# Layer-0 token scatter on the Pool queue: one scatter split into eight chained pieces, issued one half later and interleaved with the other Pool stages

A Trainium2 kernel in raw Bass, reviewed for correctness before it was run.

## The reference

~~~python
import numpy as np
import jax
import jax.numpy as jnp
def _softmax(x, axis=-1):
    return jax.nn.softmax(x, axis=axis)
def _gelu(x):
    return jax.nn.gelu(x, approximate=True)
def _silu(x):
    return jax.nn.silu(x)
def _sigmoid(x):
    return jax.nn.sigmoid(x)
def _layernorm(x, axis=-1, eps=1e-05):
    m = jnp.mean(x, axis=axis, keepdims=True)
    v = jnp.var(x, axis=axis, keepdims=True)
    return (x - m) / jnp.sqrt(v + eps)
def _scatter_add(tgt, idx, src, axis=0):
    return tgt.at[idx].add(src)
def _segment_sum(src, seg, n):
    return jax.ops.segment_sum(src, seg, n)
kernel_name = 'mk_xattn_ffn_d2_seqx_r4_3674b4'
def setup_inputs(seed: int=0):
    np.random.seed(seed)
    _w = jnp.asarray
    def _rec_inputs():
        import jax
        import jax.numpy as jnp
        _rk = jax.random.key(seed)
        x = -0.0002928 + 1 * jax.random.normal(jax.random.fold_in(_rk, 1), (32, 256, 256), jnp.float32)
        _lenS = 256 - jax.random.randint(jax.random.fold_in(_rk, 7), (32,), 0, max(1, 256 // 4) + 1, jnp.int32)
        _lenS2 = 120 - jax.random.randint(jax.random.fold_in(_rk, 8), (32,), 0, max(1, 120 // 4) + 1, jnp.int32)
        _ctx_1024P = jax.random.normal(jax.random.fold_in(_rk, 11), (32, 16, 256), jnp.float32)
        _ctx_1024c = jax.random.dirichlet(jax.random.fold_in(_rk, 511), 0.3 * jnp.ones((16,), jnp.float32), (32, 120))
        _ctx_1024t = jnp.einsum('bsk,bkd->bsd', _ctx_1024c, _ctx_1024P)
        _ctx_1024t = _ctx_1024t * jax.lax.rsqrt(jnp.mean(jnp.square(_ctx_1024t)) + 1e-12) * 0.953939
        ctx_1024 = -1.39393e-06 + 0.999914 * (_ctx_1024t + 0.3 * jax.random.normal(jax.random.fold_in(_rk, 611), (32, 120, 256), jnp.float32))
        _validS = jnp.arange(256)[None, :] < _lenS[:, None]
        _validS2 = jnp.arange(120)[None, :] < _lenS2[:, None]
        _causal = jnp.tril(jnp.ones((256, 256), dtype=bool))
        mask_BxS2_ik0 = jnp.where(jnp.broadcast_to(_validS2[:, :], (32, 120)), 0, 1).astype(jnp.int32)
        return (x, ctx_1024, mask_BxS2_ik0)
    x, ctx_1024, mask_BxS2_ik0 = _rec_inputs()
    def _L0_xattn_setup():
        import jax, jax.numpy as jnp
        import numpy as np
        DIM = 256
        NUM_HEADS = 16
        HEAD_DIM = DIM // NUM_HEADS
        SCALE = HEAD_DIM ** (-0.5)
        key = jax.random.key(seed)
        ks = jax.random.split(key, 8)
        B, QL, KL = (2, 512, 512)
        s = DIM ** (-0.5)
        return {'q': jax.random.normal(ks[0], (B, QL, DIM), jnp.float32), 'k': jax.random.normal(ks[1], (B, KL, DIM), jnp.float32), 'v': jax.random.normal(ks[2], (B, KL, DIM), jnp.float32), 'Wq': jax.random.normal(ks[3], (DIM, DIM), jnp.float32) * s, 'Wk': jax.random.normal(ks[4], (DIM, DIM), jnp.float32) * s, 'Wv': jax.random.normal(ks[5], (DIM, DIM), jnp.float32) * s, 'Wo': jax.random.normal(ks[6], (DIM, DIM), jnp.float32) * s, 'bo': jax.random.normal(ks[7], (DIM,), jnp.float32) * 0.02}
    _L0_xattn_all = _L0_xattn_setup()
    _L0_xattn_in = {k: v for k, v in _L0_xattn_all.items() if k in ('Wq', 'Wk', 'Wv', 'Wo', 'bo')}
    del _L0_xattn_all
    def _L0_ffn_setup():
        import jax, jax.numpy as jnp
        import numpy as np
        E = 16
        K = 4
        NG = 4
        TG = 2
        SCALE = 2.5
        NORM_TOPK = True
        H = 256
        I = 128
        SH_I = I * 2
        B, S = (2, 512)
        key = jax.random.key(seed)
        ks = jax.random.split(key, 9)
        def w(k, shape, fan_in):
            return jax.random.normal(k, shape, jnp.float32) * (1.0 / np.sqrt(fan_in))
        return {'hidden_states': jax.random.normal(ks[0], (B, S, H), jnp.float32), 'gate_w': w(ks[1], (E, H), H), 'gate_bias': jnp.zeros((E,), jnp.float32), 'Wg': w(ks[2], (E, I, H), H), 'Wu': w(ks[3], (E, I, H), H), 'Wd': w(ks[4], (E, H, I), I), 'Ws_g': w(ks[5], (SH_I, H), H), 'Ws_u': w(ks[6], (SH_I, H), H), 'Ws_d': w(ks[7], (H, SH_I), SH_I)}
    _L0_ffn_all = _L0_ffn_setup()
    _L0_ffn_in = {k: v for k, v in _L0_ffn_all.items() if k in ('gate_w', 'gate_bias', 'Wg', 'Wu', 'Wd', 'Ws_g', 'Ws_u', 'Ws_d')}
    del _L0_ffn_all
    def _L1_xattn_setup():
        import jax, jax.numpy as jnp
        import numpy as np
        B, LQ, LK, D = (4, 512, 512, 256)
        H = 16
        HD = D // H
        def _split_heads(x):
            b, l, _ = x.shape
            return x.reshape(b, l, H, HD).transpose(0, 2, 1, 3)
        key = jax.random.key(seed)
        ks = jax.random.split(key, 10)
        s = 0.02
        return {'hidden_states': jax.random.normal(ks[0], (B, LQ, D), jnp.float32), 'context': jax.random.normal(ks[1], (B, LK, D), jnp.float32), 'attention_mask': jax.random.randint(ks[2], (B, LK), 0, 2, jnp.int32), 'q_w': jax.random.normal(ks[3], (D, D), jnp.float32) * s, 'q_b': jnp.zeros((D,), jnp.float32), 'k_w': jax.random.normal(ks[4], (D, D), jnp.float32) * s, 'k_b': jnp.zeros((D,), jnp.float32), 'v_w': jax.random.normal(ks[5], (D, D), jnp.float32) * s, 'v_b': jnp.zeros((D,), jnp.float32)}
    _L1_xattn_all = _L1_xattn_setup()
    _L1_xattn_in = {k: v for k, v in _L1_xattn_all.items() if k in ('q_w', 'q_b', 'k_w', 'k_b', 'v_w', 'v_b')}
    del _L1_xattn_all
    def _L1_ffn_setup():
        import jax, jax.numpy as jnp
        import numpy as np
        B, S, D = (2, 512, 256)
        E, K, F = (16, 2, 128)
        FS = 256
        key = jax.random.key(seed)
        ks = jax.random.split(key, 8)
        def w(k, shape, fan_in):
            return jax.random.normal(k, shape, jnp.float32) / np.sqrt(fan_in).astype(np.float32)
        return {'x': jax.random.normal(ks[0], (B, S, D), jnp.float32), 'Wr': w(ks[1], (D, E), D), 'Wg': w(ks[2], (E, D, F), D), 'Wu': w(ks[3], (E, D, F), D), 'Wd': w(ks[4], (E, F, D), F), 'Sg': w(ks[5], (D, FS), D), 'Su': w(ks[6], (D, FS), D), 'Sd': w(ks[7], (FS, D), FS)}
    _L1_ffn_all = _L1_ffn_setup()
    _L1_ffn_in = {k: v for k, v in _L1_ffn_all.items() if k in ('Wr', 'Wg', 'Wu', 'Wd', 'Sg', 'Su', 'Sd')}
    del _L1_ffn_all
    return {'x': x, 'ctx_1024': ctx_1024, 'mask_BxS2_ik0': mask_BxS2_ik0, 'L0_xattn_Wq': _L0_xattn_in['Wq'], 'L0_xattn_Wk': _L0_xattn_in['Wk'], 'L0_xattn_Wv': _L0_xattn_in['Wv'], 'L0_xattn_Wo': _L0_xattn_in['Wo'], 'L0_xattn_bo': _L0_xattn_in['bo'], 'L0_ffn_gate_w': _L0_ffn_in['gate_w'], 'L0_ffn_gate_bias': _L0_ffn_in['gate_bias'], 'L0_ffn_Wg': _L0_ffn_in['Wg'], 'L0_ffn_Wu': _L0_ffn_in['Wu'], 'L0_ffn_Wd': _L0_ffn_in['Wd'], 'L0_ffn_Ws_g': _L0_ffn_in['Ws_g'], 'L0_ffn_Ws_u': _L0_ffn_in['Ws_u'], 'L0_ffn_Ws_d': _L0_ffn_in['Ws_d'], 'L1_xattn_q_w': _L1_xattn_in['q_w'], 'L1_xattn_q_b': _L1_xattn_in['q_b'], 'L1_xattn_k_w': _L1_xattn_in['k_w'], 'L1_xattn_k_b': _L1_xattn_in['k_b'], 'L1_xattn_v_w': _L1_xattn_in['v_w'], 'L1_xattn_v_b': _L1_xattn_in['v_b'], 'L1_ffn_Wr': _L1_ffn_in['Wr'], 'L1_ffn_Wg': _L1_ffn_in['Wg'], 'L1_ffn_Wu': _L1_ffn_in['Wu'], 'L1_ffn_Wd': _L1_ffn_in['Wd'], 'L1_ffn_Sg': _L1_ffn_in['Sg'], 'L1_ffn_Su': _L1_ffn_in['Su'], 'L1_ffn_Sd': _L1_ffn_in['Sd']}
def reference(x, ctx_1024, mask_BxS2_ik0, L0_xattn_Wq, L0_xattn_Wk, L0_xattn_Wv, L0_xattn_Wo, L0_xattn_bo, L0_ffn_gate_w, L0_ffn_gate_bias, L0_ffn_Wg, L0_ffn_Wu, L0_ffn_Wd, L0_ffn_Ws_g, L0_ffn_Ws_u, L0_ffn_Ws_d, L1_xattn_q_w, L1_xattn_q_b, L1_xattn_k_w, L1_xattn_k_b, L1_xattn_v_w, L1_xattn_v_b, L1_ffn_Wr, L1_ffn_Wg, L1_ffn_Wu, L1_ffn_Wd, L1_ffn_Sg, L1_ffn_Su, L1_ffn_Sd):
    import jax
    import jax.numpy as jnp
    def _L0_xattn_ref(q, k, v, Wq, Wk, Wv, Wo, bo):
        import jax, jax.numpy as jnp
        import numpy as np
        DIM = 256
        NUM_HEADS = 16
        HEAD_DIM = DIM // NUM_HEADS
        SCALE = HEAD_DIM ** (-0.5)
        B, QL, _ = q.shape
        KL = k.shape[1]
        qh = (q @ Wq.T).reshape(B, QL, NUM_HEADS, HEAD_DIM)
        kh = (k @ Wk.T).reshape(B, KL, NUM_HEADS, HEAD_DIM)
        vh = (v @ Wv.T).reshape(B, KL, NUM_HEADS, HEAD_DIM)
        attn = jnp.einsum('bnhc,bmhc->bhnm', qh, kh) * SCALE
        attn = jax.nn.softmax(attn, axis=-1)
        out = jnp.einsum('bhnm,bmhc->bnhc', attn, vh).reshape(B, QL, DIM)
        return out @ Wo.T + bo
    def _L0_ffn_ref(hidden_states, gate_w, gate_bias, Wg, Wu, Wd, Ws_g, Ws_u, Ws_d):
        import jax, jax.numpy as jnp
        import numpy as np
        E = 16
        K = 4
        NG = 4
        TG = 2
        SCALE = 2.5
        NORM_TOPK = True
        H = 256
        I = 128
        SH_I = I * 2
        B, S = (2, 512)
        x = hidden_states
        b, s, h = x.shape
        n = b * s
        xf = x.reshape(n, h)
        logits = xf @ gate_w.T
        scores = jax.nn.sigmoid(logits)
        sfc = scores + gate_bias
        epg = E // NG
        grp = sfc.reshape(n, NG, epg)
        g_scores = jax.lax.top_k(grp, 2)[0].sum(-1)
        _, gidx = jax.lax.top_k(g_scores, TG)
        gmask = jax.nn.one_hot(gidx, NG, dtype=sfc.dtype).sum(1)
        emask = jnp.repeat(gmask, epg, axis=1)
        masked = jnp.where(emask > 0, sfc, -jnp.inf)
        _, topk_idx = jax.lax.top_k(masked, K)
        topk_w = jnp.take_along_axis(scores, topk_idx, axis=1)
        if K > 1 and NORM_TOPK:
            topk_w = topk_w / (topk_w.sum(-1, keepdims=True) + 1e-20)
        topk_w = topk_w * SCALE
        cw = (jax.nn.one_hot(topk_idx, E, dtype=topk_w.dtype) * topk_w[..., None]).sum(1)
        hg = jnp.einsum('nh,eih->nei', xf, Wg)
        hu = jnp.einsum('nh,eih->nei', xf, Wu)
        act = jax.nn.silu(hg) * hu
        y = jnp.einsum('nei,ne,ehi->nh', act, cw, Wd)
        shared = jax.nn.silu(xf @ Ws_g.T) * (xf @ Ws_u.T) @ Ws_d.T
        y = y + shared
        return (x + y.reshape(b, s, h)).astype(hidden_states.dtype)
    def _L1_xattn_ref(hidden_states, context, attention_mask, q_w, q_b, k_w, k_b, v_w, v_b):
        import jax, jax.numpy as jnp
        import numpy as np
        B, LQ, LK, D = (4, 512, 512, 256)
        H = 16
        HD = D // H
        def _split_heads(x):
            b, l, _ = x.shape
            return x.reshape(b, l, H, HD).transpose(0, 2, 1, 3)
        q = _split_heads(hidden_states @ q_w.T + q_b)
        k = _split_heads(context @ k_w.T + k_b)
        v = _split_heads(context @ v_w.T + v_b)
        scores = jnp.einsum('bhqd,bhkd->bhqk', q, k) / jnp.sqrt(jnp.float32(HD))
        mask = (attention_mask > 0)[:, None, None, :]
        scores = jnp.where(mask, -jnp.inf, scores)
        probs = jax.nn.softmax(scores, axis=-1)
        ctx = jnp.einsum('bhqk,bhkd->bhqd', probs, v)
        ctx = ctx.transpose(0, 2, 1, 3).reshape(ctx.shape[0], ctx.shape[2], H * HD)
        return ctx
    def _L1_ffn_ref(x, Wr, Wg, Wu, Wd, Sg, Su, Sd):
        import jax, jax.numpy as jnp
        import numpy as np
        B, S, D = (2, 512, 256)
        E, K, F = (16, 2, 128)
        FS = 256
        b, s, d = x.shape
        T = b * s
        xf = x.reshape(T, d)
        shared = jax.nn.silu(xf @ Sg) * (xf @ Su) @ Sd
        probs = jax.nn.softmax(xf @ Wr, axis=-1)
        topk_p, topk_i = jax.lax.top_k(probs, K)
        n_exp = Wr.shape[1]
        cw = jnp.zeros((T, n_exp), x.dtype).at[jnp.arange(T)[:, None], topk_i].add(topk_p)
        def step(acc, ew):
            wg, wu, wd, c = ew
            y = jax.nn.silu(xf @ wg) * (xf @ wu) @ wd
            return (acc + y * c[:, None], None)
        routed, _ = jax.lax.scan(step, jnp.zeros_like(xf), (Wg, Wu, Wd, cw.T))
        return (routed + shared).reshape(b, s, d)
    x = x + _L0_xattn_ref(_layernorm(x, axis=-1), ctx_1024, ctx_1024, L0_xattn_Wq, L0_xattn_Wk, L0_xattn_Wv, L0_xattn_Wo, L0_xattn_bo)
    x = x + _L0_ffn_ref(_layernorm(x, axis=-1), L0_ffn_gate_w, L0_ffn_gate_bias, L0_ffn_Wg, L0_ffn_Wu, L0_ffn_Wd, L0_ffn_Ws_g, L0_ffn_Ws_u, L0_ffn_Ws_d)
    x = x + _L1_xattn_ref(_layernorm(x, axis=-1), ctx_1024, mask_BxS2_ik0, L1_xattn_q_w, L1_xattn_q_b, L1_xattn_k_w, L1_xattn_k_b, L1_xattn_v_w, L1_xattn_v_b)
    x = x + _L1_ffn_ref(_layernorm(x, axis=-1), L1_ffn_Wr, L1_ffn_Wg, L1_ffn_Wu, L1_ffn_Wd, L1_ffn_Sg, L1_ffn_Su, L1_ffn_Sd)
    return x
_drawn_inputs = setup_inputs
def setup_inputs(seed=0):
    import zlib
    import numpy as np
    out = dict(_drawn_inputs(seed))
    spreads = {'L0_ffn_gate_bias': (0.0, 0.1),
     'L1_xattn_q_b': (0.0, 0.8),
     'L1_xattn_k_b': (0.0, 0.8),
     'L1_xattn_v_b': (0.0, 0.1)}
    factors = {'L1_xattn_q_w': 8.0, 'L1_xattn_k_w': 8.0}
    for name, (base, spread) in spreads.items():
        noise = np.random.default_rng([zlib.crc32(name.encode()), seed]).standard_normal(out[name].shape)
        drawn = base * np.exp(spread * noise) if base else spread * noise
        out[name] = jnp.asarray(drawn.astype(out[name].dtype))
    for name, factor in factors.items():
        out[name] = (out[name] * factor).astype(out[name].dtype)
    return out
~~~

## The kernel before

This version passed the check below.

Parts that the change does not touch are left out, as marked.

~~~python
from contextlib import ExitStack
import concourse.bass as bass
import numpy as np
from concourse import mybir
ALU = mybir.AluOpType
ACT = mybir.ActivationFunctionType
AX = mybir.AxisListType
F32 = mybir.dt.float32
BF16 = mybir.dt.bfloat16
U32 = mybir.dt.uint32
I32 = mybir.dt.int32
P = 128
B, LQ, D = 32, 256, 256
LK = 120
H, HD = 16, 16
HP = 32
MSK = HD
SUM = HD
MAXROW = HD + 1
QT = LQ // P
DC = D // P
G = P // HP
HT = H // G
E, F = 16, 128
NG = 4
TOPK = (4, 2)
NTOK = B * LQ
REG = NTOK + P
NT = tuple(NTOK * k // P + E for k in TOPK)
NTMAX = 3 * P
XROWS = E * REG + E * P
SCALE = HD ** -0.5
EPS = 1e-5
BIG = 1e30
ROUTED_SCALE = 2.5
NIT = B // 2
C_ID, C_TRI, C_ONE = 0, P, 2 * P
C_IOTA = C_ONE + P
C_EBASE = C_IOTA + E
C_LOW = C_EBASE + E
C_J128 = C_LOW + E * E
C_T = C_J128 + 64
C_MH = C_T + 3
C_SEL = C_MH + 2
C_PAIR = C_SEL + HT
NCONST = C_PAIR + 2
PER = {
    "ld": (32, 48), "ga": (0, 128), "yidx": (0, 1), "var1": (1, 1), "rstd1": (1, 1), "xn1": (1, 1),
    "var2": (1, 1), "rstd2": (1, 1), "xn2": (1, 1), "xT1_ps": (1, 1), "xT1": (1, 1), "xT2_ps": (1, 1),
    "xT2": (1, 1), "K_ps": (1, 1), "V_ps": (1, 1), "Q_ps": (2, 2), "KB": (1, 1), "V": (1, 1),
    "Q": (2, 2), "S": (2, 2), "mx": (2, 2), "MT": (1, 1), "QM": (1, 1), "ST": (2, 2), "Pr": (2, 2),
    "OT_ps": (1, 1), "OT": (1, 1), "O_ps": (1, 1), "O": (1, 1), "OnT_ps": (1, 0),
    "OnT": (1, 0), "Wo": (1, 0), "xb": (1, 1), "x1": (1, 0), "lg": (1, 1), "GU": (2, 2),
    "nm": (0, 1), "th": (1, 1), "TH": (1, 1), "HS": (1, 1), "SH": (1, 1), "base": (1, 1), "aff": (1, 0),
    "st": (16, 16), "mask": (1, 1), "rank": (1, 1), "slots": (1, 1), "sc": (128, 64),
    "c_ln": (3, 8), "c_at": (5, 5), "c_ff": (1, 2), "c_rt": (26, 13),
}
ORDER = {
    "PE0": "PV:b S0:a OX:b T2:c S1:a OT2:b G:c MT:a Wo:b ST0:a U:c KV:n ST1:a T1:n SH:c Q0:n "
           "rank:c Q1:n",
    "ACT0": "OT:b xnT2:c OnT:b th:c xn1:n exp0:a TH:c xn2:b V:n aff:b xnT1:n KB:n exp1:a Q0:n "
           "Q1:n",
    "DVE0": "max0:a out:b ln1:n max1:a QM:a shift1:n x1:b shift2:b HS:c choose:c weigh:c "
           "place:c base:c",
    "Pool0": "rstd1:n xb:n rstd2:b scatter:c",
    "SP0": "load:n store:c",
    "PE1": "PV:b S0:a T2:c OX:b G:c KV:n S1:a U:c T1:n MT:a Q0:n ST0:a SH:c ST1:a rank:c Q1:n",
    "ACT1": "OT:b xnT2:c th:c V:n xn1:n TH:c xnT1:n KB:n exp0:a exp1:a Q0:n Q1:n xn2:b",
    "DVE1": "max0:a out:b ln1:n nm:c shift1:n max1:a QM:a HS:c choose:c weigh:c x1:b place:c "
           "base:c shift2:b",
    "Pool1": "rstd1:n xb:n gather:m rstd2:b scatter:c",
    "SP1": "load:n store:c",
}
def run_halves(e, engine, stages, lead=True):
    def half(u, s):
        at_role = {"a": (u, s), "b": (u, 0) if s else (u - 1, 1), "c": (u - 1, s),
                   "n": (u + 1, 0) if s else (u, 1), "m": (u + 1, s)}
        for name, role in (w.split(":") for w in ORDER[engine].split()):
            v, vs = at_role[role]
            if name in stages and not (isinstance(v, int) and not 0 <= v < NIT):
                stages[name](v, vs)
    if lead:
        half(-1, 0)
        half(-1, 1)
    half(0, 0)
    half(0, 1)
    half(1, 0)
    with e.Fori(1, NIT - 2) as u:
        half(u, 1)
        half(u + 1, 0)
    half(NIT - 2, 1)
    half(NIT - 1, 0)
    half(NIT - 1, 1)
    half(NIT, 0)
    half(NIT, 1)
def consts():
    c = np.zeros((P, NCONST), np.float32)
    c[:, C_ID:C_ID + P] = np.eye(P)
    c[:, C_TRI:C_TRI + P] = np.triu(np.ones((P, P)), 1)
    c[:, C_ONE:C_ONE + P] = 1.0
    c[:, C_IOTA:C_IOTA + E] = np.arange(E)
    c[:, C_EBASE:C_EBASE + E] = np.arange(E) * REG
    c[:, C_LOW:C_LOW + E * E] = np.tril(np.ones((E, E))).reshape(-1)
    c[:, C_J128:C_J128 + 64] = np.arange(64) * P
    c[:, C_T:C_T + 3] = np.arange(3)[None] * P + np.arange(P)[:, None]
    c[:, C_MH:C_MH + 2] = -0.5
    for i in range(HT):
        c[MAXROW + i::HP, C_SEL + i] = -1.0
    for j in range(G):
        c[j * HP:(j + 1) * HP, C_PAIR + j % 2] = 1.0
    return c
def bc(ap, axis, n):
    a = ap.unsqueeze(axis)
    shape = list(a.shape)
    shape[axis] = n
    return a.broadcast_to(shape)
def build(nc, a, out):
    ctx = ExitStack()
    def sb(name, shape, dt=F32):
        return ctx.enter_context(nc.sbuf_tensor(name, shape, dt))
    def sem(name):
        return ctx.enter_context(nc.semaphore(name))
    with ctx:
        ps = ctx.enter_context(nc.psum_tensor("ps", [P, 8, 512], F32))
        xsort = nc.dram_tensor("xsort", [XROWS, D], F32).ap()
        ysort = nc.dram_tensor("ysort", [NT[0] * P, D], F32).ap()
        based = nc.dram_tensor("based", [B, P, QT, D], F32).ap()
        mrowd = nc.dram_tensor("mrowd", [B, LK], F32).ap()
        tabd = [nc.dram_tensor(f"tabd{L}", [2, NTMAX], I32).ap() for L in range(2)]
        cst = sb("cst", [P, NCONST])
        tri16 = sb("tri16", [P, 2 * P], BF16)
        gw = [sb(f"gw{L}", [P, DC, E]) for L in range(2)]
        gbias = sb("gbias", [P, E])
        bo_bc = sb("bo_bc", [P, D])
        bv_bc = sb("bv_bc", [P, D])
        bq = [sb(f"bq{L}", [P, HT]) for L in range(2)]
        kaug = sb("kaug", [1, P])
        kb = sb("kb", [P, HT])
        kbias = [[sb(f"kbias{L}{h}", [P, HT]) for h in range(2)] for L in range(2)]
        wq = sb("wq", [P, DC, HT * P])
        wk = sb("wk", [P, DC, HT * P])
# ... lines 142 to 153 left out
        X = [sb(f"X{s}", [P, QT, D]) for s in range(2)]
        XB = [sb(f"XB{s}", [P, QT, D]) for s in range(2)]
        XL = [sb(f"XL{s}", [P, QT, D]) for s in range(2)]
        XO = [sb(f"XO{s}", [P, QT, D]) for s in range(2)]
        ctxT = [sb(f"ctxT{s}", [P, DC, LK]) for s in range(2)]
        xn = [sb(f"xn{s}", [P, QT, D]) for s in range(2)]
        xn2 = [sb(f"xn2{s}", [P, QT, D]) for s in range(2)]
        xnT = [sb(f"xnT{s}", [P, DC, LQ]) for s in range(2)]
        Q = [sb(f"Q{s}", [P, HT, LQ]) for s in range(2)]
        KB = [sb(f"KB{s}", [P, HT, 2, LK]) for s in range(2)]
        V = [sb(f"V{s}", [LK, H, HP]) for s in range(2)]
        W = [sb(f"W{s}", [P, H, LQ]) for s in range(2)]
        O = sb("O", [P, QT, D])
        mxp = sb("mxp", [P, P * QT])
        OTb = [W[s][:, 0:4, :] for s in range(2)]
        TH = [W[s][:, 4:6, :] for s in range(2)]
        HG = [W[s][:, 6:8, :] for s in range(2)]
        HU = [W[s][:, 8:10, :] for s in range(2)]
# ... lines 172 to 176 left out
        is_e = sb("is_e", [P, B, QT * 4])
        xidx = [sb(f"xidx{s}", [P, QT * 4], U32) for s in range(2)]
        st6, mv, ve, rstd, nmr = (
            [[sb(f"{n}{k}{s}", shape) for s in range(2)] for k in range(2)]
# ... lines 181 to 221 left out
        kb_s = sem("kb_s")
        def at(n, L, u, k=None):
            per = PER[n][L]
            return (NIT * PER[n][0] if L else 0) + per * u + (per if k is None else k)
        def end_phase(e, n):
            e.drain().then_inc(phase, 1)
            e.wait_ge(phase, 5 * n)
        def cc(o, n, rows=P):
            return cst[0:rows, o:o + n]
        def apart(e):
            e.nop(nofuse=True)
        def ended(n, s):
            return at(n, 1, NIT - 1)
        def ago3(u, s):
            return (u - 1, 0) if s else (u - 2, 1)
        ident = cc(C_ID, P)
        NSMALL = 16 * 16
        NSMALL1 = 16 * 5
        def run_steps(e, L, step, fours=1, prefetch=None):
            t0, last = NT[0] // 4 * L, NT[L] // 4
            def four(w, regs, steps, ahead=False):
                n4 = (w - t0) * 4
                c2 = [2 * w + i for i in range(-1, 3)]
                if regs:
                    c2 = [e.snap(c) for c in c2]
                for r in range(steps):
                    step(n4 + r, r, w, c2)
                    if r == 1 and ahead:
                        prefetch(n4 + 4)
            four(t0, False, 4)
            four(t0 + 1, False, 4)
            with e.Fori(t0 + 2, t0 + last, fours) as w:
                for k in range(fours):
                    four(e.snap(w + k), True, 4, ahead=bool(prefetch) and k < fours - 1)
            four(t0 + last, False, 4)
        def tile(k, r, w, c2):
            m = r - k
# ... lines 259 to 261 left out
        def _(e):
# ... lines 263 to 269 left out
            def wait(n, s, v):
                e.wait_ge(sig[n, s], v)
                apart(e)
            def load(L, u, s):
                b = u * 2 + s
                if not (isinstance(u, int) and L == 0 and u == 0):
                    wait("xn1", s, at("xn1", L, u, 0))
                    if L == 0:
                        wait("xb", s, at("xb", L, u, 0))
                    wait("V_ps", s, at("V_ps", L, u, 0))
                src = a["x"] if L == 0 else based
                e.dma_start(XB[s][:], src[bass.ds(b, 1)].rearrange("o p t d -> (o p) t d")
                            ).then_inc(sig["ld", s], 16)
                e.dma_start(ctxT[s][:], a["ctxT"][bass.ds(b, 1)].rearrange("o p c k -> (o p) c k")
                            ).then_inc(sig["ld", s], 16)
                if L == 1:
                    e.dma_start(mrow[s][:], mrowd[bass.ds(b, 1), :]).then_inc(sig["ld", s], 16)
            def load_first(L):
                load(L, 0, 0)
# ... lines 289 to 298 left out
            def attention_phase(L):
                def store(u, s):
                    wait("base", s, at("base", L, u))
                    e.dma_start(based[bass.ds(u * 2 + s, 1)].rearrange("o p t d -> (o p) t d"), XO[s][:]
                                ).then_inc(sig["st", s], 16)
                def load_next(u, s):
                    load(L, u, s)
                    if isinstance(u, int) and (u, s) == (1, 0):
                        load_exp(L)
                run_halves(e, f"SP{L}", {"load": load_next, "store": store}, lead=False)
                for s in range(2):
                    e.wait_ge(sig["st", s], at("st", L, NIT - 1))
            def tables(L):
                e.wait_ge(tb_s, TBN * L + TBN)
# ... lines 313 to 326 left out
            def expert_phase(L):
                t0 = NT[0] // 4 * L
                def load(r, row):
                    e.dma_start(xt[r], xsort[bass.ds(row, P), :]).then_inc(xl[r], 16)
                def store(n, pair, c):
                    for h in range(2):
                        e.wait_ge(eY[h], c)
                    apart(e)
                    e.dma_start(ysort[bass.ds(n * P, 2 * P), :].rearrange("(t p) d -> p t d", p=P),
                                yt4[:, 2 * pair:2 * pair + 2, :]).then_inc(yst[pair], 16)
                def rows(n):
                    e.load(row_regs, row_tab[0:1, bass.ds(n, 4)])
                    return [e.snap(x, min_val=0, max_val=XROWS - P) for x in row_regs]
                def four(w, regs):
# ... lines 341 to 345 left out
                    for r in range(4):
                        e.wait_ge(eT_ps[r % 2], c2[2 + r // 2])
                        apart(e)
                        load(r, row[r])
                        if r % 2 == 1 and regs:
                            store(n - 5 + r, r // 2, c2[r // 2])
                row = rows(0)
                for r in range(4):
                    load(r, row[r])
                four(t0, False)
                with e.Fori(t0 + 1, t0 + NT[L] // 4 - 1) as w:
                    four(e.snap(w), True)
                for pair in range(4):
                    store(NT[L] - 8 + 2 * pair, pair % 2, 2 * (t0 + NT[L] // 4) - 3 + pair)
                for pair in range(2):
                    e.wait_ge(yst[pair], 16 * (t0 + NT[L] // 4))
            e.wait_ge(zero_ok, 1)
            e.dma_start(xsort[E * REG:XROWS, :].rearrange("(n p) d -> p n d", p=P), bc(zero[:], 1, E)
                        ).then_inc(zfill, 16)
            e.wait_ge(init, 5)
            e.dma_start(mrowd, mask_f[:]).then_inc(mrow_st, 16)
            attention_phase(0)
            tables(0)
            end_phase(e, 1)
            expert_phase(0)
            end_phase(e, 2)
            e.wait_ge(mrow_st, 16)
            load_first(1)
            attention_phase(1)
            tables(1)
            end_phase(e, 3)
            expert_phase(1)
            end_phase(e, 4)
            with e.Fori(0, NIT) as u:
                for s in range(2):
                    e.wait_ge(sig["st", s], ended("st", s) + u * 16)
                    apart(e)
                    e.dma_start(X[s][:], based[bass.ds(u * 2 + s, 1)].rearrange("o p t d -> (o p) t d")
                                ).then_inc(sig["ld", s], 16)
                for s in range(2):
                    e.wait_ge(fin[s], u + 1)
                    apart(e)
                    e.dma_start(out[bass.ds(u * 2 + s, 1)].rearrange("o p t d -> (o p) t d"), X[s][:]
                                ).then_inc(sig["st", s], 16)
            for s in range(2):
                e.wait_ge(sig["st", s], ended("st", s) + NIT * 16)
        @block.gpsimd
        def _(e):
            e.memset(zero[:], 0.0).then_inc(zero_ok, 1)
            for s in range(2):
                e.memset(V[s][:], 0.0).then_inc(init, 1)
                e.wait_ge(init, s + 1)
            e.memset(rows_of[:], 0.0)
            e.memset(meta[:], 0.0).then_inc(init, 1)
            e.wait_ge(w_small, NSMALL)
            def scatter(L, s):
                for t in range(QT):
                    for k in range(TOPK[L]):
                        e.indirect_dma_start(
                            out=xsort, in_=xn2[s][:, t, :], in_offset=None,
                            out_offset=bass.IndirectOffsetOnAxis(
                                ap=xidx[s][:, t * 4 + k:t * 4 + k + 1], axis=0),
                        ).then_inc(sig["sc", s], 16)
            steps = [0]
            def link(ins):
                steps[0] += 1
                ins.then_inc(rows_s, 1)
                e.wait_ge(rows_s, steps[0])
            def all_rows():
                rows = rows_of[:, 0:B, :]
                link(e.tensor_copy(rows, meta[:, 0:B, 1, :]))
                for x in range(E):
                    link(e.tensor_scalar(is_e[:], meta[:, 0:B, 2, :], float(x), delta[:, x:x + 1],
                                         ALU.is_equal, ALU.mult))
                    link(e.tensor_tensor(rows, rows, is_e[:], ALU.add))
            def find_rows(s, u, k):
                e.tensor_copy(yidx[s][:], rows_of[:, bass.ds(u * 2 + s, 1), :].rearrange("p o t -> p (o t)")
                              ).then_inc(sig["yidx", s], 1)
                e.wait_ge(sig["yidx", s], k + 1)
                apart(e)
            def gather(L, s, tiles):
                for t in tiles:
                    for k in range(TOPK[L]):
                        e.indirect_dma_start(
                            out=ygath[s][:, t * 4 + k, :], out_offset=None, in_=ysort,
                            in_offset=bass.IndirectOffsetOnAxis(
                                ap=yidx[s][:, t * 4 + k:t * 4 + k + 1], axis=0),
                        ).then_inc(sig["ga", s], 16)
            def attention_phase(L):
                def rstds(u, s, k):
                    e.wait_ge(sig[f"var{k}", s], at(f"var{k}", L, u))
                    e.tensor_tensor(rstd[k - 1][s][:], ve[k - 1][s][:], cc(C_MH, 2), ALU.pow
                                    ).then_inc(sig[f"rstd{k}", s], 1)
                def add_bias(u, s):
                    if L == 0:
                        e.wait_ge(sig["ld", s], at("ld", L, u))
                        e.wait_ge(sig["x1", s], at("x1", L, u, 0))
                        e.tensor_tensor(XL[s][:], XB[s][:], bc(bo_bc[:], 1, QT), ALU.add
                                        ).then_inc(sig["xb", s], 1)
                    else:
                        e.wait_ge(sig["xn1", s], at("xn1", L, u))
                        e.tensor_tensor(XL[s][:], XL[s][:], bc(bv_bc[:], 1, QT), ALU.add
                                        ).then_inc(sig["xb", s], 1)
                def scatter_rows(u, s):
                    e.wait_ge(sig["slots", s], at("slots", L, u))
                    apart(e)
                    scatter(L, s)
                def gather_rows(u, s):
                    e.wait_ge(sig["var1", s], at("var1", L, u, 0))
                    find_rows(s, u, u)
                    gather(0, s, range(QT))
                stages = {"rstd1": lambda u, s: rstds(u, s, 1), "rstd2": lambda u, s: rstds(u, s, 2),
                          "scatter": scatter_rows}
                stages["xb"] = add_bias
                if L == 1:
                    stages["gather"] = gather_rows
                run_halves(e, f"Pool{L}", stages)
                for s in range(2):
                    e.wait_ge(sig["sc", s], at("sc", L, NIT - 1))
            for L in range(2):
                attention_phase(L)
                end_phase(e, 2 * L + 1)
                if L == 0:
                    for dst, src in ((wk, "wk1"), (wq, "wq1"), (wv, "wv1"), (wsgu, "wsgu1"), (wsd, "wsd1")):
                        e.dma_start(dst[:], a[src]).then_inc(w_small1, 16)
                all_rows()
                end_phase(e, 2 * L + 2)
            for s in range(2):
                find_rows(s, 0, NIT)
                gather(1, s, range(QT))
            with e.Fori(1, NIT) as u:
                for s in range(2):
                    e.wait_ge(fin[s], u)
                    find_rows(s, u, NIT + u)
                    gather(1, s, range(QT))
        @block.scalar
        def _(e):
            count_regs = [e.alloc_register(f"count{r}") for r in range(4)]
            def fill_up(L):
                e.wait_ge(tb_s, TBN * L + 1)
                apart(e)
                for x in range(0, E, 4):
                    e.load(count_regs, cnti[0:1, x:x + 4])
                    for r in range(4):
                        c = e.snap(count_regs[r], min_val=0, max_val=NTOK)
                        e.dma_start(xsort[bass.ds(c + (x + r) * REG, P), :], zero[:]).then_inc(zfill, 16)
                e.wait_ge(zfill, 16 + 16 * E * (L + 1))
            def attention_phase(L):
                e.wait_ge(w_small, NSMALL)
                e.wait_ge(kb_s, 2)
                def copy_xT1(u, s):
                    e.wait_ge(sig["xT1_ps", s], at("xT1_ps", L, u))
                    e.activation(xnT[s][:], ps[:, 4 * s + 1, :].rearrange("p (c q) -> p c q", c=DC),
                                 ACT.Copy).then_inc(sig["xT1", s], 1)
                def copy_xT2(u, s):
                    e.wait_ge(sig["xT2_ps", s], at("xT2_ps", L, u))
                    e.activation(xT2[1 - s], ps[:, 4 * (1 - s) + 2, :].rearrange("p (c q) -> p c q", c=DC),
                                 ACT.Copy).then_inc(sig["xT2", s], 1)
                def keys(u, s):
                    e.wait_ge(sig["K_ps", s], at("K_ps", L, u))
                    for i in range(HT):
                        for h in range(2):
# ... lines 508 to 510 left out
                    ins.then_inc(sig["KB", s], 1)
                def queries(u, s, half):
                    e.wait_ge(sig["Q_ps", s], at("Q_ps", L, u, half + 1))
                    if L == 0:
                        ins = e.activation(Q[s][:, 2 * half:2 * half + 2, :],
                                           ps[:, 4 * s + 1 - half, :].rearrange("p (i q) -> p i q", i=2),
                                           ACT.Copy)
                    else:
                        for i in range(2 * half, 2 * half + 2):
                            ins = e.activation(
                                Q[s][:, i, :], ps[:, 4 * s + 1 - half, i % 2 * LQ:(i % 2 + 1) * LQ],
                                ACT.Identity, bias=bq[L][:, i:i + 1])
                    ins.then_inc(sig["Q", s], 1)
# ... lines 524 to 539 left out
                def logits(u, s):
                    lg = ps[:, 4 * (1 - s) + 3, 0:QT * E].rearrange("p (t e) -> p t e", t=QT)
                    e.wait_ge(sig["lg", s], at("lg", L, u))
                    if L == 0:
                        e.activation(th[s][:], lg, ACT.Tanh, scale=0.5).then_inc(sig["th", s], 1)
                    else:
                        e.wait_ge(sig["nm", s], at("nm", L, u))
                        for t in range(QT):
# ... lines 548 to 558 left out
                def normalise(u, s, k):
                    c, x, dst = (("c_ln", XB if L == 0 else XL, xn), ("c_at", X, xn2))[k - 1]
                    if k == 2:
                        e.wait_ge(sig["sc", s], at("sc", L, u, 0))
                    e.wait_ge(sig[c, s], at(c, L, u))
                    for t in range(QT):
# ... lines 565 to 567 left out
                def with_normalised(u, s):
# ... lines 569 to 573 left out
                    ins.then_inc(sig["aff", s], 1)
                stages = {"aff": with_normalised, "xn1": lambda u, s: normalise(u, s, 1), "xn2": lambda u, s: normalise(u, s, 2),
                          "OT": outputs_T, "xnT1": copy_xT1, "KB": keys, "V": values,
                          "xnT2": copy_xT2, "th": logits, "TH": gates,
                          "Q0": lambda u, s: queries(u, s, 0), "Q1": lambda u, s: queries(u, s, 1),
                          "exp0": lambda u, s: exps(u, s, 0), "exp1": lambda u, s: exps(u, s, 1)}
                if L == 0:
                    stages["OnT"] = outputs_nT
                else:
                    del stages["aff"]
                run_halves(e, f"ACT{L}", stages)
            def expert_phase(L):
                def step(n, r, w, c2):
# ... lines 587 to 604 left out
        def _(e):
# ... lines 606 to 610 left out
            def link_apart(ins, c, s, L, u):
                link(ins, c, s, L, u)
                apart(e)
            for s in range(2):
                e.memset(rt[s][:], -BIG)
# ... lines 616 to 626 left out
            for L in range(2):
                for h in range(2):
                    ins = e.tensor_scalar(kbias[L][h][:], kb[:] if L else cc(C_SEL, HT),
                                          cst[:, C_PAIR + h:C_PAIR + h + 1], None, ALU.mult)
            ins.then_inc(kb_s, 1)
            def combine(s, src, acc, lk, K):
                for k in range(K):
                    for t in range(QT):
                        c = t * 4 + k
                        ins = e.scalar_tensor_tensor(out=acc[s][:, t, :], in0=ygath[s][:, c, :],
                                                     scalar=mg[s][:, 0, c:c + 1],
                                                     in1=(acc if k else src)[s][:, t, :],
                                                     op0=ALU.mult, op1=ALU.add)
                        if t == QT - 1 and k < K - 1:
                            lk(ins)
                return ins
            def attention_phase(L):
                xin = XB if L == 0 else XL
                def stats(c, u, s, x, k):
                    for t in range(QT):
# ... lines 647 to 650 left out
                    link(ins, c, s, L, u)
                    e.tensor_scalar(ve[k - 1][s][:], mv[k - 1][s][:, :, 1], EPS, None, ALU.add
                                    ).then_inc(sig[f"var{k}", s], 1)
                def shift(c, u, s, k):
# ... lines 655 to 657 left out
                def ln1(u, s):
                    count["c_ln", s] = 0
                    lk = lambda i: link(i, "c_ln", s, L, u)
                    e.wait_ge(sig["ld", s], at("ld", L, u))
                    if L == 1:
                        e.wait_ge(sig["ga", s], at("ga", L, u))
                        lk(e.tensor_copy(mg[s][:], meta[:, bass.ds(u * 2 + s, 1)].rearrange("p o k t -> p (o k) t")))
                        lk(combine(s, XB, XL, lk, TOPK[0]))
                    stats("c_ln", u, s, xin, 1)
                def shift1(u, s):
# ... lines 668 to 683 left out
                def outputs(u, s):
# ... lines 685 to 690 left out
                    if L == 0:
                        ins.then_inc(sig["O", s], 1)
                    else:
                        link(ins, "c_at", s, L, u)
                        e.wait_ge(sig["xb", s], at("xb", L, u))
                        e.tensor_tensor(X[s][:], XL[s][:], O[:], ALU.add).then_inc(sig["O", s], 1)
                def x1(u, s):
                    if L == 0:
                        e.wait_ge(sig["Wo", s], at("Wo", L, u))
                        e.wait_ge(sig["xb", s], at("xb", L, u))
                        e.tensor_tensor(X[s][:], ps[:, 4 * s + 1, :].rearrange("p (t d) -> p t d", t=QT),
                                        XL[s][:], ALU.add).then_inc(sig["x1", s], 1)
                        e.wait_ge(sig["x1", s], at("x1", L, u))
                    else:
                        e.wait_ge(sig["O", s], at("O", L, u))
                    stats("c_at", u, s, X, 2)
                def shift2(u, s):
                    shift("c_at", u, s, 2)
                    if L == 0:
                        link(e.tensor_scalar(rstd_1[s][:], rstd[1][s][:], 1.0, None, ALU.add), "c_at", s, L, u)
                    assert count["c_at", s] == PER["c_at"][L], count
                def greatest_logit(u, s):
                    e.wait_ge(sig["lg", s], at("lg", L, u))
                    apart(e)
                    count["c_ff", s] = 0
                    for t in range(QT):
# ... lines 717 to 719 left out
                    e.tensor_scalar(rt[s][:, 0:2],
                                    rt[s][:, 16:32].rearrange("p (t m) -> p t m", t=2)[:, :, 0],
                                    -1.0, None, ALU.mult).then_inc(sig["nm", s], 1)
                def hidden(u, s):
                    if L == 0:
# ... lines 725 to 735 left out
                def base(u, s):
                    e.wait_ge(sig["SH", s], at("SH", L, u))
                    if L == 0:
                        e.wait_ge(sig["aff", s], at("aff", L, u))
                    else:
                        e.wait_ge(sig["st", s], at("st", L, u, 0))
                    sh = ps[:, 4 * (1 - s) + 2, :].rearrange("p (t d) -> p t d", t=QT)
                    e.tensor_tensor(XO[s][:], sh, (XO if L == 0 else X)[s][:], ALU.add).then_inc(sig["base", s], 1)
                def choose(u, s):
                    count["c_rt", s] = 0
                    e.wait_ge(sig["th", s], at("th", L, u))
                    choose_experts(L, u, s)
                def place(u, s):
                    place_rows(L, u, s)
                    assert count["c_rt", s] == PER["c_rt"][L], count
                stages = {
                    "out": outputs, "x1": x1, "shift2": shift2, "HS": hidden,
                    "ln1": ln1, "choose": choose, "weigh": lambda u, s: weigh_experts(L, u, s),
                    "shift1": shift1, "base": base, "place": place,
                }
                for r in range(2):
                    stages[f"max{r}"] = lambda u, s, r=r: maxima(u, s, r)
                stages["QM"] = lower
                if L == 1:
                    stages["nm"] = greatest_logit
                run_halves(e, f"DVE{L}", stages)
            def choose_experts(L, u, s):
                K = TOPK[L]
                r = rt[s]
                lk = lambda i: link(i, "c_rt", s, L, u)
                lka = lambda i: link_apart(i, "c_rt", s, L, u)
                tv = r[:, 32:48].rearrange("p (t m) -> p t m", t=QT)
                oh = r[:, 256:256 + QT * 4 * E].rearrange("p (t k e) -> p t k e", t=QT, k=4)[:, :, 0:K, :]
# ... lines 769 to 771 left out
                if L == 0:
                    sc = r[:, 48:80].rearrange("p (t e) -> p t e", t=QT)
                    sfc = r[:, 80:112].rearrange("p (t e) -> p t e", t=QT)
                    lk(e.tensor_scalar(sc, th[s][:], 0.5, 0.5, ALU.mult, ALU.add))
                    lk(e.tensor_tensor(sfc, sc, bc(gbias[:], 1, QT), ALU.add))
                    g4 = r[:, 80:112].rearrange("p (g m) -> p g m", m=4)
                    pr = r[:, 112:160].rearrange("p (g m) -> p g m", m=6)
# ... lines 779 to 799 left out
                    mk = r[:, 220:252].rearrange("p (t e) -> p t e", t=QT)
                else:
                    sc = r[:, 48:80].rearrange("p (t e) -> p t e", t=QT)
                    lk(e.tensor_reduce(r[:, 4:6], th[s][:], AX.X, ALU.add))
                    lk(e.reciprocal(r[:, 6:8], r[:, 4:6]))
                    lka(e.tensor_tensor(sc, th[s][:], bc(r[:, 6:8], 2, E), ALU.mult))
                    mk = sc
                for t in range(QT):
                    ins = e.max(tv[:, t, :], mk[:, t, :])
# ... lines 809 to 817 left out
            def weigh_experts(L, u, s):
                K = TOPK[L]
                r = rt[s]
                lk = lambda i: link(i, "c_rt", s, L, u)
                tv = r[:, 32:48].rearrange("p (t m) -> p t m", t=QT)
                oh = r[:, 256:256 + QT * 4 * E].rearrange("p (t k e) -> p t k e", t=QT, k=4)[:, :, 0:K, :]
                tmp = r[:, 384:384 + QT * 4 * E].rearrange("p (t k e) -> p t k e", t=QT, k=4)[:, :, 0:K, :]
                wk_ = mt[s][:, 0, :].rearrange("p (t k) -> p t k", t=QT)[:, :, 0:K]
                sc = r[:, 48:80].rearrange("p (t e) -> p t e", t=QT)
                if L == 0:
                    lk(e.tensor_tensor(tmp, oh, bc(sc, 2, K), ALU.mult))
# ... lines 829 to 836 left out
            def place_rows(L, u, s):
                K = TOPK[L]
# ... lines 839 to 855 left out
                e.tensor_copy(xidx[s][:].rearrange("p (t k) -> p t k", t=QT)[:, :, 0:K], sk_
                              ).then_inc(sig["slots", s], 1)
            def tables(L):
                n = [TBN * L]
# ... lines 860 to 915 left out
            with e.Fori(0, NIT) as u:
# ... lines 917 to 923 left out
                for s in range(2):
                    e.wait_ge(sig["ld", s], ended("ld", s) + 16 * (u + 1))
                    e.wait_ge(sig["ga", s], ended("ga", s) + 64 * (u + 1))
                    lkf(s)(e.tensor_copy(mg[s][:], meta[:, bass.ds(u * 2 + s, 1)].rearrange("p o k t -> p (o k) t")))
                    combine(s, X, X, lkf(s), TOPK[1]).then_inc(fin[s], 1)
                assert num[0] == C1N, num
        @block.tensor
        def _(e):
            expert_regs = [[e.alloc_register(f"expert{k}{r}") for r in range(8)] for k in range(2)]
            def attention_phase(L):
# ... lines 934 to 947 left out
                def KV(u, s):
# ... lines 949 to 965 left out
                    mm.then_inc(sig["V_ps", s], 1)
                def project_q(u, s, half):
                    if half == 0:
                        e.wait_ge(sig["xT1", s], at("xT1", L, u))
# ... lines 970 to 977 left out
                def S(u, s, r):
                    if r == 0:
                        e.wait_ge(sig["Q", s], at("Q", L, u))
                        v, vs = ago3(u, s)
                        if not (isinstance(v, int) and v < 0):
                            e.wait_ge(sig["base", vs], at("base", L, v))
                            e.wait_ge(sig["slots", vs], at("slots", L, v))
                    else:
                        e.wait_ge(sig["mx", s], at("mx", L, u, 1))
# ... lines 987 to 1044 left out
                def T2(u, s):
                    e.wait_ge(sig["xn2", s], at("xn2", L, u))
                    transpose_x(4 * (1 - s) + 2, xn2[s]).then_inc(sig["xT2_ps", s], 1)
                def logits_gate(u, s):
                    e.wait_ge(sig["xT2", s], at("xT2", L, u))
# ... lines 1050 to 1055 left out
                    products(u, s, 0)
                def products(u, s, half):
                    if half == 1:
                        e.wait_ge(sig["th", s], at("th", L, u))
# ... lines 1060 to 1096 left out
            def expert_phase(L):
# ... lines 1098 to 1105 left out
                def step(n, r, w, c2):
# ... lines 1107 to 1118 left out
                    if not (edge and n < 4):
# ... lines 1120 to 1122 left out
                        e.matmul(ps[:, 6 + h, 0:D], hT[h], wd[:, bass.ds(x * D, D)],
                                 start=True, stop=True).then_inc(eD[h], 1)
                    if not (edge and n >= NT[L]):
                        e.wait_ge(xl[r], 16 * w + 16)
# ... lines 1127 to 1141 left out
TBN = 16
# ... lines 1143 to 1185 left out
def kernel(**inputs):
# ... lines 1187 to 1190 left out
    a = {k[3:]: nc.dram_tensor(k, v.shape, mybir.dt.from_np(v.dtype), kind="ExternalInput").ap()
         for k, v in arrays.items()}
    out = nc.dram_tensor("out_x", (B, P, QT, D), F32, kind="ExternalOutput").ap()
# ... lines 1194 to 1198 left out
~~~

## The change

In layer 0 each half-step used to issue all eight indirect scatters of a token tile as one burst at the end of the Pool half. The new version makes each scatter its own stage, `sc0` to `sc7`, and delays the set by one half through a new role `d`. Each piece waits for the one before it, and `rstd1`, `rstd2` and `xb` are placed among or after the pieces, so that small Pool operations are not queued behind a long run of descriptor generation. An extra trailing half drains the last item, and layer 1 keeps its single burst.

~~~diff
--- before.py
+++ after.py
@@ -61,20 +61,21 @@
     "ACT0": "OT:b xnT2:c OnT:b th:c xn1:n exp0:a TH:c xn2:b V:n aff:b xnT1:n KB:n exp1:a Q0:n "
            "Q1:n",
     "DVE0": "max0:a out:b ln1:n max1:a QM:a shift1:n x1:b shift2:b HS:c choose:c weigh:c "
            "place:c base:c",
-    "Pool0": "rstd1:n xb:n rstd2:b scatter:c",
+    "Pool0": "sc0:d sc1:d sc2:d sc3:d sc4:d rstd1:n sc5:d sc6:d sc7:d rstd2:b xb:n",
     "SP0": "load:n store:c",
     "PE1": "PV:b S0:a T2:c OX:b G:c KV:n S1:a U:c T1:n MT:a Q0:n ST0:a SH:c ST1:a rank:c Q1:n",
     "ACT1": "OT:b xnT2:c th:c V:n xn1:n TH:c xnT1:n KB:n exp0:a exp1:a Q0:n Q1:n xn2:b",
     "DVE1": "max0:a out:b ln1:n nm:c shift1:n max1:a QM:a HS:c choose:c weigh:c x1:b place:c "
            "base:c shift2:b",
     "Pool1": "rstd1:n xb:n gather:m rstd2:b scatter:c",
     "SP1": "load:n store:c",
 }
-def run_halves(e, engine, stages, lead=True):
+def run_halves(e, engine, stages, lead=True, tail=False):
     def half(u, s):
         at_role = {"a": (u, s), "b": (u, 0) if s else (u - 1, 1), "c": (u - 1, s),
+                   "d": (u - 1, 0) if s else (u - 2, 1),
                    "n": (u + 1, 0) if s else (u, 1), "m": (u + 1, s)}
         for name, role in (w.split(":") for w in ORDER[engine].split()):
             v, vs = at_role[role]
             if name in stages and not (isinstance(v, int) and not 0 <= v < NIT):
@@ -92,8 +93,10 @@
     half(NIT - 1, 0)
     half(NIT - 1, 1)
     half(NIT, 0)
     half(NIT, 1)
+    if tail:
+        half(NIT + 1, 0)
 def consts():
     c = np.zeros((P, NCONST), np.float32)
     c[:, C_ID:C_ID + P] = np.eye(P)
     c[:, C_TRI:C_TRI + P] = np.triu(np.ones((P, P)), 1)
@@ -397,16 +400,14 @@
                 e.wait_ge(init, s + 1)
             e.memset(rows_of[:], 0.0)
             e.memset(meta[:], 0.0).then_inc(init, 1)
             e.wait_ge(w_small, NSMALL)
-            def scatter(L, s):
-                for t in range(QT):
-                    for k in range(TOPK[L]):
-                        e.indirect_dma_start(
-                            out=xsort, in_=xn2[s][:, t, :], in_offset=None,
-                            out_offset=bass.IndirectOffsetOnAxis(
-                                ap=xidx[s][:, t * 4 + k:t * 4 + k + 1], axis=0),
-                        ).then_inc(sig["sc", s], 16)
+            def scatter_one(s, t, k):
+                e.indirect_dma_start(
+                    out=xsort, in_=xn2[s][:, t, :], in_offset=None,
+                    out_offset=bass.IndirectOffsetOnAxis(
+                        ap=xidx[s][:, t * 4 + k:t * 4 + k + 1], axis=0),
+                ).then_inc(sig["sc", s], 16)
             steps = [0]
             def link(ins):
                 steps[0] += 1
                 ins.then_inc(rows_s, 1)
@@ -448,9 +449,18 @@
                                         ).then_inc(sig["xb", s], 1)
                 def scatter_rows(u, s):
                     e.wait_ge(sig["slots", s], at("slots", L, u))
                     apart(e)
-                    scatter(L, s)
+                    for t in range(QT):
+                        for k in range(TOPK[L]):
+                            scatter_one(s, t, k)
+                def scatter_piece(u, s, m):
+                    if m == 0:
+                        e.wait_ge(sig["slots", s], at("slots", L, u))
+                    else:
+                        e.wait_ge(sig["sc", s], at("sc", L, u, 16 * m))
+                    apart(e)
+                    scatter_one(s, m // 4, m % 4)
                 def gather_rows(u, s):
                     e.wait_ge(sig["var1", s], at("var1", L, u, 0))
                     find_rows(s, u, u)
                     gather(0, s, range(QT))
@@ -458,9 +468,12 @@
                           "scatter": scatter_rows}
                 stages["xb"] = add_bias
                 if L == 1:
                     stages["gather"] = gather_rows
-                run_halves(e, f"Pool{L}", stages)
+                else:
+                    for m in range(8):
+                        stages[f"sc{m}"] = lambda u, s, m=m: scatter_piece(u, s, m)
+                run_halves(e, f"Pool{L}", stages, tail=True)
                 for s in range(2):
                     e.wait_ge(sig["sc", s], at("sc", L, NIT - 1))
             for L in range(2):
                 attention_phase(L)
~~~

## The check

The check is the build for the chip, then a run in the instruction-level simulator with its race detector on. The run must end, and the outputs must be finite and agree with the reference within bounds. The ways it can end:

A. it passes
B. a data race: two accesses to the same memory (SBUF, PSUM or DRAM) that nothing orders, a PSUM bank conflict among them
C. a semaphore race: a wait that different increments can meet, or an increment or clear that is not ordered with a wait and can change what the wait sees
D. deadlock or hang: instructions wait on each other for ever, whether the build finds the cycle, the simulator stops, or the run times out
E. NaN or inf turns up in an output or on the way
F. wrong values: finite, but they differ from the reference by more than the check allows
G. a read of memory that was never written or still holds another tile's data, or an access out of bounds
H. the build refuses the kernel: no space, an operand or instruction that the hardware rules do not allow, or a check of the builder such as low-precision accumulation
I. the chip stops the program with an error

## The review, before the run

Number the halves h = 2u+s. The roles then name items: `a` is h, `b` is h-1, `c` is h-2, `n` is h+1, and the new `d` is h-3.

**Trip coverage.**
- Before the loop, `d` is negative in every half up to (1,0), so those pieces are skipped.
- The first loop half (1,1) takes (0,0). The second, (2,0), takes (0,1).
- The last loop half (NIT-2,0) takes (NIT-4,1), and half (NIT-2,1) continues with (NIT-3,0).
- Half (NIT,1) takes (NIT-1,0), and the added `half(NIT + 1, 0)` takes (NIT-1,1).
- Every item is scattered exactly once. In the tail every other role falls outside `0 <= v < NIT`, so layer 1 issues nothing there.

**Counts on `sc`.** `PER["sc"]` is 128 for layer 0, which is eight pieces of 16. Piece m waits for 128u+16m, exactly the pieces already issued. The final wait `at("sc", L, NIT - 1)` is 2048 and is reached after the tail. `m // 4, m % 4` matches column `t * 4 + k`, and `m=m` binds the closure correctly.

**Piece 0 has no `sc` wait.** It waits for `slots` of item u. That follows `xn2` of item u through T2, the logits and `th`. `normalise` with k == 2 waits `at("sc", L, u, 0)` = 128u. Piece 7 of the previous item with the same s has therefore landed, and no increment is ambiguous.

**`xn2[s]` reuse.** ACT half h writes item h-1 after all scatters of h-3, now issued in Pool half h. The semaphore still covers all eight pieces.

**`xidx[s]` reuse.** `place` for h-1 runs in DVE half h+1 and depends on that same `xn2`. The old `xidx` values are consumed before they are overwritten.

**Deadlock: the place deserving least trust.** Pool half h proceeds in this order:
- `sc0` needs `slots` of h-3, from DVE half h-1.
- `rstd1:n` needs `ln1:n` of DVE half h.
- `sc5` to `sc7` need only earlier DMA completions.
- `rstd2:b` needs `x1:b` of DVE half h. That in turn needs `xb` of item h-1, done in Pool half h-2, and `Wo:b`.
- `xb:n` needs `x1` of h-1, already implied by `var2`, and `ld` of h+1.

ACT `xn2:b` in half h waits for `sc7`, but it already had to wait for `rstd2`, which follows `sc7` on Pool. Nothing Pool needs in half h lies behind ACT's `xn2:b` of that half: `OT`, `OnT`, `xnT2` and `th` all precede it. SP's load of h+1 needs `xb` of h-1 from Pool half h-2. No cycle closes.

**Moving `xb`.** It still waits for `x1` before rewriting `XL[s]`. SP waits on `xb` before refilling `XB[s]`, and DVE waits on it before reading `XL`. No visible consumer relied on its former position ahead of `rstd2`.

**`rstd[1][s]` rewrite.** The ACT reader of h-3 must finish first. Pool passes `slots` of h-3 at `sc0` before `rstd2`, so the ordering that the old `scatter:c` wait gave is kept. `rstd[0][s]` is ordered through `xn1`, the SP load, `ld` and `var1`.

**DRAM.** The last scatters can overlap ACT's `fill_up`. Scatter slots lie below each expert's count and the fill starts at that count, so the rows are disjoint. The old version had no ordering there either. Expert reads follow `end_phase`, which Pool reaches only after its final `sc` wait.

**Build.** The extra symbolic waits have the same form as DVE's chained `link` waits. Shapes, dtypes and numerics are unchanged. Hidden lines in `place_rows` and `tables` could hold a further `sc` wait, but at most for an older item, which stays consistent.

Chances: A 0.88, B 0.04, C 0.02, D 0.03, E 0.005, F 0.01, G 0.005, H 0.01, I 0.00.

Forecast: A

## The result

The version passed the check. It also gave the right result on a Trainium2 chip.

## Which parts matter

Each of these was run through the same check:

- the change without its part at lines 65 to 65 (from `"Pool0": "rstd1:n xb:n rstd2:b scatter:c",`) of the kernel before: passed the check

## Why

The version passed the check. The run that kept the old `Pool0` string passed too. That run issues layer 0's scatters through the old `scatter:c` burst, so role `d`, the new stage functions and the tail half do no harm when unused. It does not test the moves inside the new string one by one.

**Front placement and the delay.** Number halves and items 2u+s. In half h, DVE code order is `shift1:n x1:b shift2:b … place:c`, and Pool code order is now `sc0:d … rstd1:n … rstd2:b xb:n`. `sc0` waits for `slots` of item h-3, which DVE's `place:c` produced in half h-1, so `sc0` needs nothing from DVE's current half.

With role `c` at the same position, `sc0` would need `place:c` of DVE half h. That stage stands behind `shift2:b`, which reads `rstd[1][s]` from Pool's `rstd2:b`, and `rstd2:b` stands behind `sc0`. This would be a deadlock (not run). The old order escaped it by putting `scatter:c` last.

**Trip coverage.** `NIT` is 16, so items are 0 to 31. Without the tail, the last half is (16,1), number 33, and role `d` reaches item 30. `half(NIT + 1, 0)` is number 34 and covers item 31. Without it, `sig["sc", 1]` would stop at 15·128 = 1920 while Pool waits for 2048, and Pool would hang (not run). Layer 1's counts start from that same 2048. In the tail half its roles fall outside the range, so it issues nothing.

**One scatter in flight per semaphore.** Piece m waits for `at("sc", L, u, 16 * m)` before it is issued. Later pieces therefore cannot feed the count it waits for. Piece 0 has only the `slots` wait. Slots of item (u, s) follow from `xn2` of that item, through T2, the logits and `th`, and `normalise` first waits for 128u. The previous piece 7 has thus landed. A wait of `16 * (m - 1)` would leave two scatters in flight and make intermediate counts ambiguous (not run).

**`xn2[s]` and `xidx[s]`.** ACT's `xn2:b` in half h overwrites the source of item h-3's scatters, which Pool now issues in the same half. The line `e.wait_ge(sig["sc", s], at("sc", L, u, 0))` counts all eight pieces. It adds no cycle, because `xn2` already depends on `rstd2`, which follows `sc7` on Pool. `place` of item h-1 depends on that `xn2`, so `xidx[s]` is rewritten only after the scatters have landed.

**`rstd[1][s]`.** `rstd2:b` of item h-1 rewrites it. Its `var2` wait covers `x1:b` in DVE half h, after `place:c` of item h-3 in half h-1. That `place` follows item h-3's `xn2` and `shift2`, the earlier readers.

**`xb` moved last.** It still waits for `ld` and `x1`. For item h+1 that is the `x1` of item h-1, which is already done once `rstd2:b` has seen `var2` of item h-1. SP half h+2 and DVE half h+2 are the first to need the result.

**Not settled.** `place_rows` is left out in part, so it is inferred that scatter rows lie below the counts at which ACT's `fill_up` starts. The body of `shift` and the inner lines of `normalise` are left out too, so their waits and reads of `rstd[1][s]` are inferred. No timing is shown, so nothing says whether the interleave helps.

## On a chip

The version also gave the right result on a Trainium2 chip. A simulator pass alone would leave open the real completion order of the scatters. The Trainium skill, page "DMA: Bandwidth & Descriptors", says DMAs sharing one semaphore can meet a count before the earlier one has landed, and in layer 0 the code avoids this within each `sc` semaphore by its chained waits and, at the item boundary, by ACT's wait for 128u.

## The review in hindsight

The forecast was right. The deciding step was numbering halves and items on one scale and finding that "`sc0` needs `slots` of h-3, from DVE half h-1", so nothing at the head of the Pool half waits for the current `place`. The exact count of 2048 with the tail half, and the chain from `xn2` to `slots` that covers piece 0, closed two further risks.

Two places are thinner than they could be. The review lists the dependency but does not say that role `c` in the same position would close a cycle through `shift2:b` and `rstd2:b`, which is the reason the delay matters. It also states "Scatter slots lie below each expert's count" as fact, although the lines that compute the slots are left out. Its fallback, that the old version had no ordering there either, was the sounder ground, as far as the printed lines show.

## What to carry to other kernels

When a stage moves to the front of an engine's repeated schedule, check that what it waits for was produced in an earlier half, or at least ahead of everything that waits on this engine. When a stage is delayed by one more step, check whether the trailing steps still reach its last item; comparing the semaphore's final total with the final wait is one way to see it. When a burst of DMAs on one semaphore becomes a chain, check that each intermediate count can be reached only when every piece it stands for has fully landed, with no later piece on that semaphore in flight, including across the item boundary.
